# A change to a kernel

A Trainium2 kernel in Tile for eight cores. Each change is traced through the code before it is run; then its result is given, and at the end why.

## The inputs

From the reference program:

~~~python
kernel_name = 'mk_prb_d1_jaxref_r2_8f5806'
_drawn_inputs = setup_float32
def setup_float32(seed: int=0):
    np.random.seed(seed)
    _w = jnp.asarray
    def _L0_attn_setup():
        import jax, jax.numpy as jnp
        import numpy as np
        D_MODEL = 512
        N_HEADS = 64
        D_HEAD = D_MODEL // N_HEADS
        B = 2
        S = 1024
        def _xavier(key, fan):
            lim = np.sqrt(6.0 / (2 * fan)).astype(np.float32)
            return jax.random.uniform(key, (fan, fan), dtype=jnp.float32, minval=-lim, maxval=lim)
        key = jax.random.key(0)
        ks = jax.random.split(key, 9)
        blim = 1.0 / np.sqrt(D_MODEL)
        def bias(k):
            return jax.random.uniform(k, (D_MODEL,), dtype=jnp.float32, minval=-blim, maxval=blim)
        return {'x': jax.random.normal(ks[0], (B, S, D_MODEL), dtype=jnp.float32), 'Wq': _xavier(ks[1], D_MODEL), 'bq': bias(ks[2]), 'Wk': _xavier(ks[3], D_MODEL), 'bk': bias(ks[4]), 'Wv': _xavier(ks[5], D_MODEL), 'bv': bias(ks[6]), 'Wo': _xavier(ks[7], D_MODEL), 'bo': jnp.zeros((D_MODEL,), dtype=jnp.float32), 'beta': jnp.zeros((1,), dtype=jnp.float32)}
    _L0_attn_in = _L0_attn_setup()
    def _L0_ffn_setup():
        import jax, jax.numpy as jnp
        import numpy as np
        FP8_MAX = 448.0
        key = jax.random.key(0)
        k_x, k_w, k_b = jax.random.split(key, 3)
        B, S, IN, OUT = (4, 4096, 512, 512)
        x = jax.random.normal(k_x, (B, S, IN), dtype=jnp.float32)
        w_fp32 = jax.random.normal(k_w, (OUT, IN), dtype=jnp.float32)
        weight_fp8 = w_fp32.astype(jnp.float8_e4m3fn).astype(jnp.float32)
        bias = jax.random.normal(k_b, (OUT,), dtype=jnp.float32)
        input_scale = jnp.ones((1,), dtype=jnp.float32)
        weight_scale = jnp.ones((1,), dtype=jnp.float32)
        return {'x': x, 'weight_fp8': weight_fp8, 'bias': bias, 'input_scale': input_scale, 'weight_scale': weight_scale}
    _L0_ffn_in = _L0_ffn_setup()
    _d = {'L0_attn_x': _L0_attn_in['x'], 'L0_attn_Wq': _L0_attn_in['Wq'], 'L0_attn_bq': _L0_attn_in['bq'], 'L0_attn_Wk': _L0_attn_in['Wk'], 'L0_attn_bk': _L0_attn_in['bk'], 'L0_attn_Wv': _L0_attn_in['Wv'], 'L0_attn_bv': _L0_attn_in['bv'], 'L0_attn_Wo': _L0_attn_in['Wo'], 'L0_attn_bo': _L0_attn_in['bo'], 'L0_attn_beta': _L0_attn_in['beta'], 'L0_ffn_weight_fp8': _L0_ffn_in['weight_fp8'], 'L0_ffn_bias': _L0_ffn_in['bias'], 'L0_ffn_input_scale': _L0_ffn_in['input_scale'], 'L0_ffn_weight_scale': _L0_ffn_in['weight_scale']}
    _x0 = _d['L0_attn_x']
    _d['L0_attn_x'] = jax.random.normal(jax.random.fold_in(jax.random.key(0), 1), (4, 2048, 512), dtype=_x0.dtype)
    del _x0
    return _d
def setup_float32(seed=0):
    import zlib
    import numpy as np
    out = dict(_drawn_inputs(seed))
    spreads = {'L0_attn_bo': (0.0, 0.8)}
    factors = {'L0_attn_Wq': 8.0,
     'L0_attn_bq': 24.819,
     'L0_attn_Wk': 8.0,
     'L0_attn_bk': 27.858,
     'L0_attn_Wv': 8.0,
     'L0_attn_bv': 8.0,
     'L0_attn_Wo': 8.0}
    for name, (base, spread) in spreads.items():
        noise = np.random.default_rng([zlib.crc32(name.encode()), seed]).standard_normal(out[name].shape)
        drawn = base * np.exp(spread * noise) if base else spread * noise
        out[name] = jnp.asarray(drawn.astype(out[name].dtype))
    for name, factor in factors.items():
        out[name] = (out[name] * factor).astype(out[name].dtype)
    return out
def setup_inputs():
    return {k: jnp.asarray(v).astype(jnp.bfloat16) for k, v in setup_float32(0).items()}
~~~

## The kernel

This version passes the check below.

~~~python
import ml_dtypes
import numpy as np
import concourse.bass as bass
from concourse import mybir
from concourse.libnrt import (
    PhysicalAddress,
    get_dma_mask_from_physical,
    logical_to_physical_core_id,
)
BF = mybir.dt.bfloat16
F32 = mybir.dt.float32
OP = mybir.AluOpType
AF = mybir.ActivationFunctionType
ET = mybir.EngineType
AX = mybir.AxisListType
U16 = mybir.dt.uint16
def input_shard_spec():
    return {"L0_attn_x": (("core_a", "core_b"), "hbm", None)}
def _consts():
    p = np.arange(128)
    t = np.zeros((128, 748), np.float32)
    head = (p[:, None] // 8) % 4
    t[:, 0:4] = head == np.arange(4)[None]
    t[:, 4:76] = (p[:, None] // 8) % 8 == (np.arange(72) // 9)[None]
    t[:, 76:108] = np.arange(32)[None] >= (p[:, None] % 32)
    t[:, 108:236] = np.eye(128)
    t[:, 236:748] = -1.0 * ((p[:, None] % 64) == (np.arange(512) // 8)[None])
    return t.astype(ml_dtypes.bfloat16)
def _peer(arm, rank):
    core = arm.logical - arm.logical % 8 + rank
    phys = logical_to_physical_core_id(core, arm.node_id_4)
    pa = PhysicalAddress.from_phys(phys, node_id=arm.node_id_4)
    return pa, get_dma_mask_from_physical(arm.pa.phys, pa.phys)
def _mask_between(arm, src, dst):
    base = arm.logical - arm.logical % 8
    s = logical_to_physical_core_id(base + src, arm.node_id_4)
    d = logical_to_physical_core_id(base + dst, arm.node_id_4)
    return get_dma_mask_from_physical(s, d)
def kernel(tc, ins, outs):
    from contextlib import ExitStack
    nc = tc.nc
    x = ins["L0_attn_x"]
    W = {n: ins["L0_attn_W" + n] for n in "qkvo"}
    W["f"] = ins["L0_ffn_weight_fp8"]
    out = outs[0]
    NB = 8
    V, A, G, PE = nc.vector, nc.scalar, nc.gpsimd, nc.tensor
    def bc(ap, shape):
        return ap.broadcast_to(shape)
    es = ExitStack()
    with es:
        P1 = es.enter_context(tc.tile_pool(name="p1", bufs=1))
        Q2 = es.enter_context(tc.tile_pool(name="q2", bufs=2))
        PT = es.enter_context(tc.tile_pool(name="pt", bufs=1, space=bass.MemoryType.PSUM))
        PW = es.enter_context(tc.tile_pool(name="pw", bufs=1, space=bass.MemoryType.PSUM))
        PX = es.enter_context(tc.tile_pool(name="px", bufs=1, space=bass.MemoryType.PSUM))
        PS = es.enter_context(tc.tile_pool(name="ps", bufs=3, space=bass.MemoryType.PSUM))
        PO = es.enter_context(tc.tile_pool(name="po", bufs=1, space=bass.MemoryType.PSUM))
        ph1 = ExitStack()
        R1 = ph1.enter_context(tc.tile_pool(name="r1", bufs=1))
        R2 = ph1.enter_context(tc.tile_pool(name="r2", bufs=2))
        R3 = ph1.enter_context(tc.tile_pool(name="r3", bufs=3))
        es.enter_context(tc.manual_schedule())
        x_sb = P1.tile([128, NB, 512], BF, name="x_sb")
        xr = x.rearrange("o (b p) d -> p (o b) d", p=128)
        WT = {n: P1.tile([128, 4, 512], BF, name="wt_" + n) for n in "kqvfo"}
        def load_x(eng, b, n):
            eng.dma_start(x_sb[:, b : b + n, :], xr[:, b : b + n, :])
        def load_w(n):
            nc.sync.dma_start_transpose(WT[n][:], W[n][:, :])
        load_x(nc.sync, 0, 1)
        load_w("k")
        load_x(A, 1, 1)
        table = nc.inline_tensor(_consts(), name="ctab")
        cst = P1.tile([128, 748], BF, name="cst")
        nc.sync.dma_start(cst[:], table[:])
        load_w("q")
        load_x(nc.sync, 4, 2)
        load_x(nc.sync, 6, 2)
        load_w("v")
        mask4 = P1.tile([128, 4], F32, name="mask4")
        smask = cst[:, 4:76]
        causal = cst[:, 76:108]
        ident = cst[:, 108:236]
        headneg = cst[:, 236:748]
        warm = P1.tile([128, 1], F32, name="warm")
        ones = P1.tile([1, 128], BF, name="ones")
        mhalf = P1.tile([128, 2], F32, name="mhalf")
        zero = P1.tile([128, 512], BF, name="zero")
        V.memset(warm[:], 0.0)
        V.memset(zero[:], 0.0)
        V.memset(ones[:], 1.0)
        V.memset(mhalf[:], -0.5)
        first = P1.tile([1, 128], BF, name="first")
        V.memset(first[:], 0.0)
        V.memset(first[:, 0:1], -1.0)
        A.activation(warm[:], warm[:], AF.Exp)
        load_x(A, 2, 2)
        idle = PW.tile([128, 512], F32, name="w")
        def spin(n):
            for _ in range(n):
                PE.matmul(idle[:], zero[:, 0:128], zero[:], start=True, stop=True)
        rows = R1.tile([1, 3, 512], BF, name="rows")
        for i, n in enumerate("kqv"):
            G.dma_start(rows[:, i, :], ins["L0_attn_b" + n][:].unsqueeze(0))
        scal = P1.tile([128, 4], BF, name="scal")
        for i, n in enumerate(("L0_attn_beta", "L0_ffn_input_scale", "L0_ffn_weight_scale")):
            G.dma_start(scal[:, i : i + 1], ins[n][:].unsqueeze(0).broadcast_to([128, 1]))
        be = P1.tile([128, 1], F32, name="be")
        sw = P1.tile([128, 1], F32, name="sw")
        rin = P1.tile([128, 1], F32, name="rin")
        rbc = R1.tile([128, 2, 512], BF, name="rbc")
        crow = P1.tile([128, 512], F32, name="crow")
        vbd = [P1.tile([128, 2, 4, 4, 144], BF, name=f"vbd{i}") for i in range(2)]
        carry = P1.tile([128, 4, 72], BF, name="carry")
        csend = P1.tile([128, 4, 72], BF, name="csend")
        out_sb = x_sb
        mv = P1.tile([128, NB, 2], F32, name="mv")
        st6 = P1.tile([128, NB, 6], F32, name="st6")
        pk = P1.tile([128, NB, 2], F32, name="pk")
        pky = P1.tile([128, NB, 2], F32, name="pky")
        vep = P1.tile([128, NB], F32, name="vep")
        MAG = float(1.5 * 2 ** 14)
        xnT, xqT, qT, kT, xns, xqs = {}, {}, {}, {}, {}, {}
        def stats(b):
            V.bn_stats(st6[:, b, :], x_sb[:, b, :])
            V.bn_aggr(mv[:, b, :], st6[:, b, :])
        def scales(b):
            bs = slice(b, b + 2)
            V.tensor_scalar(vep[:, bs], mv[:, bs, 1], 1e-5, None, OP.add)
            G.tensor_tensor(pk[:, bs, 0], vep[:, bs], mhalf[:], OP.pow)
        def offsets(b):
            bs = slice(b, b + 2)
            V.scalar_tensor_tensor(pk[:, bs, 1], mv[:, bs, 0], -1.0, pk[:, bs, 0], OP.mult, OP.mult)
        def center(b):
            A.activation(xns[b // 2][:, b % 2, :], x_sb[:, b, :], AF.Identity, bias=pk[:, b, 1:2], scale=pk[:, b, 0:1])
            G.memset(xns[b // 2][:, b % 2, 0:1], 1.0)
        def new_xn(pr):
            xns[pr] = R2.tile([128, 2, 512], BF, name="xn")
            xnT[pr] = R3.tile([128, 2, 4, 128], BF, name="xnT")
        def flip_xn(pr):
            nc.sync.dma_start_transpose(xnT[pr][:].rearrange("p b k t -> p (b k) t"), xns[pr][:].rearrange("p b d -> p (b d)"))
        ys = {}
        def quant(b):
            ys[b] = R2.tile([128, 512], F32, name="y")
            A.activation(ys[b][:], x_sb[:, b, :], AF.Identity, bias=pky[:, b, 1:2], scale=pky[:, b, 0:1])
        def quant2(b):
            pr, j = b // 2, b % 2
            if j == 0:
                xqs[pr] = R2.tile([128, 2, 512], BF, name="xq")
            xq = xqs[pr][:, j, :]
            hi = ys[b][:].bitcast(U16).rearrange("p (n two) -> p n two", two=2)[:, :, 1]
            V.tensor_scalar(xq.bitcast(U16), hi, 8.0, None, OP.add)
            V.tensor_scalar(xq.bitcast(U16), xq.bitcast(U16), 0xFFF0, None, OP.bitwise_and)
            V.tensor_scalar(xq, xq, MAG, MAG, OP.add, OP.subtract)
            V.tensor_scalar(xq, xq, 448.0, -448.0, OP.min, OP.max)
            if j:
                flip_to(xqT, xqs, "xqT", pr, (0, 1))
        wbs, fps = {}, {}
        def fold_row(n):
            fps[n] = PS.tile([128, 512], F32, name="s")
            PE.matmul(fps[n][:], ones[:], WT[n][0:1, 0, :], start=True, stop=True, skip_group_check=True)
            wbs[n] = R2.tile([128, 512], BF, name="wb")
            A.copy(wbs[n][:], fps[n][:])
        def fold_bias(i, n):
            PE.matmul(fps[n][:], first[:], rows[:, i, :], start=False, stop=True, skip_group_check=True)
        def fold_sub(n):
            for k in range(1, 4):
                V.tensor_tensor(WT[n][:, k, :], WT[n][:, k, :], wbs[n][:], OP.subtract)
            V.tensor_tensor(WT[n][:, 0, :], WT[n][:, 0, :], fps[n][:], OP.subtract)
        v_sb = P1.tile([128, NB, 4, 16, 9], BF, name="v_sb")
        sall = P1.tile([128, NB, 4, 4, 72], BF, name="sall")
        acc = PO.tile([128, 2, 512], F32, name="o")
        run = acc[:, 0, 0:288].rearrange("p (g e) -> p g e", e=72)
        acx = PX.tile([128, 512], F32, name="x")
        loc = [a[:, 0:432].rearrange("p (g j e) -> p g j e", g=2, j=3) for a in (acc[:, 1, :], acx[:])]
        kx, qx, kps, qps, ms, mTs, zs = {}, {}, {}, {}, {}, {}, {}
        def proj(n, b):
            ps = PS.tile([128, 512], F32, name="s")
            for k in (1, 2, 3, 0):
                PE.matmul(ps[:], xnT[b // 2][:, b % 2, k, :], WT[n][:, k, :], start=(k == 1), stop=(k == 0), skip_group_check=True)
            return ps
        def peak_k(b):
            ms[b] = R3.tile([128, 128], BF, name="m")
            V.tensor_reduce(ms[b][:, 0:64], kps[b][:].rearrange("p (h d) -> p h d", d=8), AX.X, OP.max)
        def peak_q(b):
            V.tensor_reduce(ms[b][:, 64:128], qps[b][:].rearrange("p (h d) -> p h d", d=8), AX.X, OP.max)
        def turn(b):
            mps = PT.tile([128, 128], BF, name="t")
            PE.transpose(mps[:], ms[b][:], ident)
            mTs[b] = R3.tile([128, 128], BF, name="mT")
            A.copy(mTs[b][:], mps[:])
        def expo(b):
            pr, j = b // 2, b % 2
            if j == 0:
                kx[pr] = R3.tile([128, 2, 512], BF, name="kx")
                qx[pr] = R2.tile([128, 2, 512], BF, name="qx")
            PE.matmul(kps[b][:], mTs[b][0:64, :], headneg[0:64, :], start=False, stop=True, skip_group_check=True)
            PE.matmul(qps[b][:], mTs[b][64:128, :], headneg[64:128, :], start=False, stop=True, skip_group_check=True)
            A.activation(kx[pr][:, j, :], kps[b][:], AF.Exp, scale=be[:])
        def expo_q(b):
            pr, j = b // 2, b % 2
            A.activation(qx[pr][:, j, :], qps[b][:], AF.Exp, scale=be[:])
        def sums(b):
            pr, j = b // 2, b % 2
            k3 = kx[pr][:, j, :].rearrange("p (h d) -> p h d", d=8)
            if b == NB - 1:
                zs[b] = R2.tile([128, 16, 4], F32, name="z1")
                V.tensor_reduce(zs[b][:].rearrange("p a h -> p (a h)"), k3, AX.X, OP.add)
                return
            z4 = R2.tile([128, 64, 4], F32, name="z4")
            z2 = R2.tile([128, 64, 2], F32, name="z2")
            zs[b] = R2.tile([128, 16, 4], F32, name="z1")
            G.tensor_tensor(z4[:], k3[:, :, 0:4], k3[:, :, 4:8], OP.add)
            G.tensor_tensor(z2[:], z4[:, :, 0:2], z4[:, :, 2:4], OP.add)
            G.tensor_tensor(zs[b][:].rearrange("p a h -> p (a h)"), z2[:, :, 0], z2[:, :, 1], OP.add)
        def invert(b):
            with nc.allow_low_precision(reason="one weight per key, in numerator and denominator alike"):
                V.reciprocal(v_sb[:, b, :, :, 8], zs[b][:].rearrange("p a h -> p h a"))
        vps = {}
        def project_v(b, ks):
            if ks[0] == 1:
                vps[b] = PW.tile([128, 64, 8], F32, name="w")
            for k in ks:
                PE.matmul(vps[b][:].rearrange("p (h a) d -> p h a d", h=4), xnT[b // 2][:, b % 2, k, :], WT["v"][:, k, :].rearrange("p (a h d) -> p h a d", h=4, d=8), start=(k == 1), stop=(k == 0))
        def values(b):
            vv = v_sb[:, b, :, :, :].rearrange("p h a e -> p (h a) e")
            V.tensor_tensor(vv[:, :, 0:8], vps[b][:], bc(vv[:, :, 8:9], [128, 64, 8]), OP.mult)
        def states(b):
            pr, jb = b // 2, b % 2
            for j in (3, 0, 1, 2) if b == NB - 1 else range(4):
                n = 32 * j + 32
                for g in range(4):
                    for u in range(2):
                        a = 4 * g + 2 * u
                        rr = slice(64 * u, 64 * u + 64)
                        dst = loc[g // 2][rr, g % 2, j, :] if j < 3 else run[rr, g, :]
                        st = (j == 0 and g % 2 == 0) if j < 3 else (b == 0 and g == 0)
                        PE.matmul(dst.rearrange("p (i h e) -> p i h e", i=2, h=4), kx[pr][0:n, jb, 32 * a : 32 * a + 64], v_sb[0:n, b, :, a : a + 2, :].rearrange("p h i e -> p i h e"), start=st, stop=True, skip_group_check=True)
        def keep(b):
            A.copy(sall[:, b + 1, :, 3, :] if b < NB - 1 else csend[:], run)
            for gp in range(2):
                A.copy(sall[:, b, 2 * gp : 2 * gp + 2, 0:3, :], loc[gp])
        def flip_to(d, s, nm, pr, js):
            if 0 in js:
                d[pr] = P1.tile([128, 2, 4, 128], BF, name=f"{nm}{pr}")
            sl = slice(js[0], js[-1] + 1)
            nc.sync.dma_start_transpose(d[pr][:, sl, :, :].rearrange("p b k t -> p (b k) t"), s[pr][:, sl, :].rearrange("p b d -> p (b d)"))
        def flip(b):
            pr, j = b // 2, b % 2
            if pr < 3 and j == 0:
                return
            js = (j,) if pr == 3 else (0, 1)
            flip_to(kT, kx, "kT", pr, js)
            flip_to(qT, qx, "qT", pr, js)
        PD = es.enter_context(tc.tile_pool(name="pd", bufs=1, space=bass.MemoryType.DRAM))
        vd = [PD.tile([256, 576], BF, name=f"vd{i}") for i in range(4)]
        def drain(pr):
            nc.sync.dma_start(vd[pr][:].rearrange("(b p) f -> p b f", p=128), v_sb[:, 2 * pr : 2 * pr + 2, :, :, :].rearrange("p b h a e -> p b (h a e)"))
        def fill(pr):
            t = vbd[pr % 2]
            for h in range(4):
                nc.sync.dma_start(
                    t[32 * h : 32 * h + 32, :, :, h, :].rearrange("p b j f -> p (b j) f"),
                    vd[pr][:].rearrange("(q s) (h f) -> h s q f", s=32, f=144)[h],
                )
        pts, kbds = {}, {}
        def widen(b):
            pr, pj = b // 2, b % 2
            kbds[b] = Q2.tile([128, 16, 4, 32], BF, name="kbd")
            for h in range(4):
                src = kT[pr][:, pj, :, :].rearrange("p g (j s) -> p (g j) s", s=32)
                if h < 3:
                    V.tensor_scalar(kbds[b][:, :, h, :], src, mask4[:, h : h + 1], None, OP.mult)
                else:
                    A.activation(kbds[b][:, :, h, :], src, AF.Copy, scale=mask4[:, h : h + 1])
        def tidy(b):
            V.tensor_tensor(sall[:, b, :, 3, :], sall[:, b, :, 3, :], carry[:], OP.add)
            f = sall[:, b, :, :, :].rearrange("p g j e -> p (g j) e")
            V.tensor_tensor(f, f, bc(smask.unsqueeze(1), [128, 16, 72]), OP.mult)
        def scores(b):
            pr, pj = b // 2, b % 2
            sc = [PS.tile([128, 16, 32], F32, name="s") if i < 3 else (PX if b else PT).tile([128, 16, 32], F32, name="x" if b else "t") for i in range(4)]
            for g in range(4):
                for j in range(4):
                    for i in range(4):
                        rr = slice(32 * i, 32 * i + 32)
                        PE.matmul(sc[i][:, 4 * g + j, :], kbds[b][rr, 4 * g + j, :, :].rearrange("p h s -> p (h s)"), qT[pr][rr, pj, g, 32 * j : 32 * j + 32], start=True, stop=True)
            pts[b] = [Q2.tile([128, 16, 32], BF, name=f"pt{i}") for i in range(4)]
            return sc
        def pour(b, sc, i):
            A.copy(pts[b][i][:], sc[i][:])
        def gate(b, i):
            (G if i < 2 else V).tensor_tensor(pts[b][i][:], pts[b][i][:], bc(causal.unsqueeze(1), [128, 16, 32]), OP.mult)
        def local(b, ob, first):
            pr, pj = b // 2, b % 2
            for i in range(4):
                for g in range(4):
                    a = 4 * g + i
                    for j in range(4):
                        PE.matmul(ob[32 * j : 32 * j + 32, i // 2, 72 * g + 36 * (i % 2) : 72 * g + 36 * (i % 2) + 36].rearrange("p (h e) -> p h e", e=9), pts[b][i][:, 4 * g + j, :], vbd[pr % 2][:, pj, j, :, 9 * a : 9 * a + 9], start=(first and g == 0 and i % 2 == 0), stop=True, skip_group_check=True)
        def past(b, ob, first):
            pr, pj = b // 2, b % 2
            for g in range(4):
                for u in range(2):
                    rr = slice(64 * u, 64 * u + 64)
                    PE.matmul(ob[:, u, 72 * g : 72 * g + 72], qT[pr][rr, pj, g, :], sall[rr, b, g, 3, :], start=(first and g == 0), stop=True, skip_group_check=True)
            for g in range(4):
                for j in range(1, 4):
                    for u in range(2):
                        rr = slice(64 * u, 64 * u + 64)
                        cs = slice(32 * j, 32 * j + 32)
                        PE.matmul(ob[cs, u, 72 * g : 72 * g + 72], qT[pr][rr, pj, g, cs], sall[rr, b, g, j - 1, :], start=False, stop=True, skip_group_check=True, tile_position=(64 * u, 32 * j))
        def normalize(b, ob):
            o_sb = Q2.tile([128, 4, 128], BF, name="o_sb")
            rd = Q2.tile([128, 2, 32], F32, name="rd")
            of = ob[:, :, 0:288].rearrange("p u (q e) -> p u q e", e=9)
            V.reciprocal(rd[:], of[:, :, :, 8])
            on = o_sb[:].rearrange("p g (i f) -> p g i f", i=4)
            for u in range(2):
                V.tensor_tensor(
                    on[:, :, 2 * u : 2 * u + 2, :].rearrange("p g i (h d) -> p g (i h) d", d=8),
                    ob[:, u, 0:288].rearrange("p (g q e) -> p g q e", g=4, e=9)[:, :, :, 0:8],
                    bc(rd[:, u, :].rearrange("p (g q) -> p g q", g=4).unsqueeze(3), [128, 4, 8, 8]), OP.mult)
            return o_sb
        def ffn(b):
            pr, pj = b // 2, b % 2
            fo = PW.tile([128, 512], F32, name="w")
            for k in range(4):
                PE.matmul(fo[:], xqT[pr][:, pj, k, :], WT["f"][:, k, :], start=(k == 0), stop=False)
            return fo
        def turn_o(b, o_sb):
            tps = PT.tile([128, 4, 128], BF, name="t")
            for g in range(4):
                PE.transpose(tps[:, g, :], o_sb[:, g, :], ident)
            oT = Q2.tile([128, 4, 128], BF, name="oT")
            A.copy(oT[:], tps[:])
            return oT
        def finish(b, fo, oT):
            for k in range(4):
                PE.matmul(fo[:], oT[:, k, :], WT["o"][:, k, :], start=False, stop=(k == 3))
            V.tensor_tensor(out_sb[:, b, :], fo[:], xc[:, b, :], OP.add)
        spin(12)
        stats(0)
        stats(1)
        scales(0)
        G.memset(vbd[0][:].bitcast(F32), 0.0)
        G.memset(vbd[1][:].bitcast(F32), 0.0)
        new_xn(0)
        fold_row("k")
        for b in range(2):
            V.tensor_scalar(xns[0][:, b, :], x_sb[:, b, :], mv[:, b, 0:1], pk[:, b, 0:1], OP.subtract, OP.mult)
            V.memset(xns[0][:, b, 0:1], 1.0)
            tp = PS.tile([128, 4, 128], BF, name="s")
            for k in range(4):
                PE.transpose(tp[:, k, :], xns[0][:, b, 128 * k : 128 * k + 128], ident)
            A.copy(xnT[0][:, b, :, :], tp[:])
        fold_bias(0, "k")
        spin(3)
        fold_sub("k")
        A.activation(be[:], scal[:, 0:1], AF.Exp)
        for t in range(NB + 2):
            on = t < NB
            if t in (1, 2):
                c = 2 * t + 2
                stats(c)
                stats(c + 1)
                scales(c)
            if on:
                kps[t] = proj("k", t)
                peak_k(t)
                if t == 0:
                    fold_row("q")
                    fold_bias(1, "q")
                    fold_sub("q")
                    stats(2)
                    stats(3)
                    scales(2)
                qps[t] = proj("q", t)
            if t == 8:
                widen(0)
            if 0 <= t - 1 < NB:
                invert(t - 1)
            if on:
                peak_q(t)
            if t == 0:
                fold_row("v")
            if 0 <= t - 2 < NB:
                states(t - 2)
            if 0 <= t - 1 < NB:
                project_v(t - 1, (1, 2))
            if on:
                turn(t)
            if 0 <= t - 1 < NB:
                project_v(t - 1, (3, 0))
            if t == 0:
                fold_bias(2, "v")
            if on:
                expo(t)
                expo_q(t)
                sums(t)
            if 0 <= t - 2 < NB:
                keep(t - 2)
            if 0 <= t - 1 < NB:
                values(t - 1)
            if t == 8:
                widen(1)
                sc = scores(0)
            for b in {2: (0,), 3: (1,), 4: (2, 3), 5: (4, 5), 6: (6, 7)}.get(t, ()):
                quant2(b)
            if t == 0:
                fold_sub("v")
                offsets(0)
                offsets(2)
                V.tensor_tensor(sw[:], scal[:, 1:2], scal[:, 2:3], OP.mult)
                V.reciprocal(rin[:], scal[:, 1:2])
                V.tensor_scalar(pky[:, 0:4, :], pk[:, 0:4, :], rin[:], None, OP.mult)
                V.tensor_copy(mask4[:], cst[:, 0:4])
                G.memset(carry[:], 0.0)
                G.memset(sall[:, 0, :, 3, :], 0.0)
            if t in (1, 2):
                c = 2 * t + 2
                offsets(c)
                V.tensor_scalar(pky[:, c : c + 2, :], pk[:, c : c + 2, :], rin[:], None, OP.mult)
            if t < 3:
                new_xn(t + 1)
                center(2 * t + 2)
                center(2 * t + 3)
                flip_xn(t + 1)
            if t == 0:
                load_w("f")
                load_w("o")
            if t == 2:
                for i, n in enumerate(("L0_attn_bo", "L0_ffn_bias")):
                    G.dma_start(rbc[:, i, :], ins[n][:].unsqueeze(0).broadcast_to([128, 512]))
            if t == 3:
                V.tensor_scalar(WT["f"][:], WT["f"][:], sw[:], None, OP.mult)
                G.tensor_tensor(crow[:], rbc[:, 0, :], rbc[:, 1, :], OP.add)
            for b in {1: (0,), 2: (1,), 3: (2, 3), 4: (4, 5), 5: (6, 7)}.get(t, ()):
                quant(b)
            if on:
                flip(t)
            if t >= 2 and t % 2 == 0:
                drain(t // 2 - 1)
            if t == 4:
                fill(0)
            if t == 5:
                fill(1)
            if t == 8:
                for i in range(2):
                    pour(0, sc, i)
        xc = x_sb
        ph1.close()
        PR = es.enter_context(tc.tile_pool(name="pr", bufs=1, reuse_waits="tile"))
        recv = PR.tile([128, 7, NB, 512], BF, name="recv")
        outf = out.rearrange("n (h b p) d -> n h p b d", p=128, b=NB)
        def ship(b):
            for arm in tc.SwitchCoreId([ET.Pool, ET.SP], n=128):
                r = arm.logical % 8
                if r:
                    pa, m = _peer(arm, 0)
                    cc.remote_dma(recv[:, r - 1, b, :], out_sb[:, b, :], remote_sem=cc.sems[1 + b], pid=pa.pnc, routing_id=pa.rid, dma_engine_mask=m)
                else:
                    n = sum(bin(_mask_between(arm, s, 0)).count("1") for s in range(1, 8))
                    nc.sync.dma_start(outf[0, 0, :, b, :], out_sb[:, b, :])
                    cc.wait_inc(cc.sems[1 + b], n, acquire=[recv[:, :, b, :]])
                    for s in range(1, 8):
                        nc.sync.dma_start(outf[s // 2, s % 2, :, b, :], recv[:, s - 1, b, :])
        pour(0, sc, 2)
        pour(0, sc, 3)
        for i in range(4):
            gate(0, i)
        fo = ffn(0)
        cc = es.enter_context(tc.collective(replica_groups=[list(range(8))], shared_outs=[carry[:], recv[:]], sems=9))
        for arm in tc.SwitchCoreId([ET.Pool], n=128):
            r = arm.logical % 8
            if r % 2 == 0:
                pa, m = _peer(arm, r + 1)
                cc.remote_dma(carry[:], csend[:], remote_sem=cc.sems[0], pid=pa.pnc, routing_id=pa.rid, dma_engine_mask=m)
            else:
                cc.wait_inc(cc.sems[0], bin(_mask_between(arm, r - 1, r)).count("1"), acquire=[carry[:]])
        for b in range(NB + 1):
            on, more = b < NB, b + 1 < NB
            if b:
                oT = turn_o(b - 1, o_sb)
                if on:
                    pour(b, sc, 2)
                    pour(b, sc, 3)
                if more:
                    widen(b + 1)
                    tidy(b + 1)
                if on:
                    gate(b, 2)
                    gate(b, 3)
            if on:
                ob = PO.tile([128, 2, 512], F32, name="o")
            if b:
                if on:
                    past(b, ob, True)
                finish(b - 1, fo, oT)
            if on:
                local(b, ob, b == 0)
                if b == 0:
                    sc = scores(1)
                    tidy(0)
                    past(b, ob, False)
                    tidy(1)
                G.tensor_tensor(x_sb[:, b, :], x_sb[:, b, :], crow[:], OP.add)
            if b in (1, 3):
                fill(2 + b // 2)
            if b:
                ship(b - 1)
            if more and b:
                sc = scores(b + 1)
            if on:
                o_sb = normalize(b, ob)
                if b:
                    fo = ffn(b)
            if more:
                for i in range(2):
                    pour(b + 1, sc, i)
                    gate(b + 1, i)
~~~

## The check

Each version is built for the chip and then run in the instruction-level simulator with its race detector on. The run must end, and the outputs must be finite and agree with the reference within bounds. A version can fail by a data race, a semaphore race, a deadlock, NaN or inf, wrong values, a read of memory that it has not written, or a refusal by the build. The simulator fills memory that was never written with NaN and refuses most reads of bytes that still belong to an earlier tile. Tile gives a tile its slot at its first write; tiles of one tag take their slots in the order in which the code first writes them, while other ready work may be reordered; a deadlock over slots is found when the kernel is built.

## Change 1, to the kernel above

~~~diff
--- before.py
+++ after.py
@@ -56,6 +56,8 @@
         PX = es.enter_context(tc.tile_pool(name="px", bufs=1, space=bass.MemoryType.PSUM))
         PS = es.enter_context(tc.tile_pool(name="ps", bufs=3, space=bass.MemoryType.PSUM))
         PO = es.enter_context(tc.tile_pool(name="po", bufs=1, space=bass.MemoryType.PSUM))
+        K2 = es.enter_context(tc.tile_pool(name="k2", bufs=2))
+        K3 = es.enter_context(tc.tile_pool(name="k3", bufs=3))
         ph1 = ExitStack()
         R1 = ph1.enter_context(tc.tile_pool(name="r1", bufs=1))
         R2 = ph1.enter_context(tc.tile_pool(name="r2", bufs=2))
@@ -142,20 +144,27 @@
             nc.sync.dma_start_transpose(xnT[pr][:].rearrange("p b k t -> p (b k) t"), xns[pr][:].rearrange("p b d -> p (b d)"))
         ys = {}
         def quant(b):
-            ys[b] = R2.tile([128, 512], F32, name="y")
-            A.activation(ys[b][:], x_sb[:, b, :], AF.Identity, bias=pky[:, b, 1:2], scale=pky[:, b, 0:1])
-        def quant2(b):
-            pr, j = b // 2, b % 2
-            if j == 0:
+            if b % 2 == 0:
+                ys[b // 2] = R2.tile([128, 2, 512], F32, name="y")
+            A.activation(ys[b // 2][:, b % 2, :], x_sb[:, b, :], AF.Identity, bias=pky[:, b, 1:2], scale=pky[:, b, 0:1])
+        def quant_steps():
+            for pr in range(4):
                 xqs[pr] = R2.tile([128, 2, 512], BF, name="xq")
-            xq = xqs[pr][:, j, :]
-            hi = ys[b][:].bitcast(U16).rearrange("p (n two) -> p n two", two=2)[:, :, 1]
-            V.tensor_scalar(xq.bitcast(U16), hi, 8.0, None, OP.add)
-            V.tensor_scalar(xq.bitcast(U16), xq.bitcast(U16), 0xFFF0, None, OP.bitwise_and)
-            V.tensor_scalar(xq, xq, MAG, MAG, OP.add, OP.subtract)
-            V.tensor_scalar(xq, xq, 448.0, -448.0, OP.min, OP.max)
-            if j:
+                xq = xqs[pr][:].rearrange("p b d -> p (b d)")
+                hi = ys[pr][:].rearrange("p b d -> p (b d)").bitcast(U16).rearrange("p (n two) -> p n two", two=2)[:, :, 1]
+                V.tensor_scalar(xq.bitcast(U16), hi, 8.0, None, OP.add)
+                yield
+                V.tensor_scalar(xq.bitcast(U16), xq.bitcast(U16), 0xFFF0, None, OP.bitwise_and)
+                yield
+                V.tensor_scalar(xq, xq, MAG, MAG, OP.add, OP.subtract)
+                yield
+                V.tensor_scalar(xq, xq, 448.0, -448.0, OP.min, OP.max)
                 flip_to(xqT, xqs, "xqT", pr, (0, 1))
+                yield
+        steps = quant_steps()
+        def requant(n):
+            for _ in range(n):
+                next(steps)
         wbs, fps = {}, {}
         def fold_row(n):
             fps[n] = PS.tile([128, 512], F32, name="s")
@@ -181,20 +190,20 @@
                 PE.matmul(ps[:], xnT[b // 2][:, b % 2, k, :], WT[n][:, k, :], start=(k == 1), stop=(k == 0), skip_group_check=True)
             return ps
         def peak_k(b):
-            ms[b] = R3.tile([128, 128], BF, name="m")
+            ms[b] = K3.tile([128, 128], BF, name="m")
             V.tensor_reduce(ms[b][:, 0:64], kps[b][:].rearrange("p (h d) -> p h d", d=8), AX.X, OP.max)
         def peak_q(b):
             V.tensor_reduce(ms[b][:, 64:128], qps[b][:].rearrange("p (h d) -> p h d", d=8), AX.X, OP.max)
         def turn(b):
             mps = PT.tile([128, 128], BF, name="t")
             PE.transpose(mps[:], ms[b][:], ident)
-            mTs[b] = R3.tile([128, 128], BF, name="mT")
+            mTs[b] = K3.tile([128, 128], BF, name="mT")
             A.copy(mTs[b][:], mps[:])
         def expo(b):
             pr, j = b // 2, b % 2
             if j == 0:
-                kx[pr] = R3.tile([128, 2, 512], BF, name="kx")
-                qx[pr] = R2.tile([128, 2, 512], BF, name="qx")
+                kx[pr] = K3.tile([128, 2, 512], BF, name="kx")
+                qx[pr] = K2.tile([128, 2, 512], BF, name="qx")
             PE.matmul(kps[b][:], mTs[b][0:64, :], headneg[0:64, :], start=False, stop=True, skip_group_check=True)
             PE.matmul(qps[b][:], mTs[b][64:128, :], headneg[64:128, :], start=False, stop=True, skip_group_check=True)
             A.activation(kx[pr][:, j, :], kps[b][:], AF.Exp, scale=be[:])
@@ -205,12 +214,12 @@
             pr, j = b // 2, b % 2
             k3 = kx[pr][:, j, :].rearrange("p (h d) -> p h d", d=8)
             if b == NB - 1:
-                zs[b] = R2.tile([128, 16, 4], F32, name="z1")
+                zs[b] = K2.tile([128, 16, 4], F32, name="z1")
                 V.tensor_reduce(zs[b][:].rearrange("p a h -> p (a h)"), k3, AX.X, OP.add)
                 return
-            z4 = R2.tile([128, 64, 4], F32, name="z4")
-            z2 = R2.tile([128, 64, 2], F32, name="z2")
-            zs[b] = R2.tile([128, 16, 4], F32, name="z1")
+            z4 = K2.tile([128, 64, 4], F32, name="z4")
+            z2 = K2.tile([128, 64, 2], F32, name="z2")
+            zs[b] = K2.tile([128, 16, 4], F32, name="z1")
             G.tensor_tensor(z4[:], k3[:, :, 0:4], k3[:, :, 4:8], OP.add)
             G.tensor_tensor(z2[:], z4[:, :, 0:2], z4[:, :, 2:4], OP.add)
             G.tensor_tensor(zs[b][:].rearrange("p a h -> p (a h)"), z2[:, :, 0], z2[:, :, 1], OP.add)
@@ -237,8 +246,9 @@
                         dst = loc[g // 2][rr, g % 2, j, :] if j < 3 else run[rr, g, :]
                         st = (j == 0 and g % 2 == 0) if j < 3 else (b == 0 and g == 0)
                         PE.matmul(dst.rearrange("p (i h e) -> p i h e", i=2, h=4), kx[pr][0:n, jb, 32 * a : 32 * a + 64], v_sb[0:n, b, :, a : a + 2, :].rearrange("p h i e -> p i h e"), start=st, stop=True, skip_group_check=True)
+        def keep_run(b):
+            A.copy(sall[:, b + 1, :, 3, :] if b < NB - 1 else csend[:], run)
         def keep(b):
-            A.copy(sall[:, b + 1, :, 3, :] if b < NB - 1 else csend[:], run)
             for gp in range(2):
                 A.copy(sall[:, b, 2 * gp : 2 * gp + 2, 0:3, :], loc[gp])
         def flip_to(d, s, nm, pr, js):
@@ -359,55 +369,47 @@
         spin(3)
         fold_sub("k")
         A.activation(be[:], scal[:, 0:1], AF.Exp)
-        for t in range(NB + 2):
-            on = t < NB
+        slots = {3: (2, 2), 4: (1, 2), 5: (1, 2), 6: (1, 2), 7: (2, 1)}
+        for t in range(NB):
             if t in (1, 2):
                 c = 2 * t + 2
                 stats(c)
                 stats(c + 1)
                 scales(c)
-            if on:
-                kps[t] = proj("k", t)
-                peak_k(t)
-                if t == 0:
-                    fold_row("q")
-                    fold_bias(1, "q")
-                    fold_sub("q")
-                    stats(2)
-                    stats(3)
-                    scales(2)
-                qps[t] = proj("q", t)
-            if t == 8:
-                widen(0)
-            if 0 <= t - 1 < NB:
+            kps[t] = proj("k", t)
+            peak_k(t)
+            if t == 0:
+                fold_row("q")
+                fold_bias(1, "q")
+                fold_sub("q")
+                stats(2)
+                stats(3)
+                scales(2)
+            qps[t] = proj("q", t)
+            peak_q(t)
+            if t:
                 invert(t - 1)
-            if on:
-                peak_q(t)
+            requant(slots.get(t, (0, 0))[0])
             if t == 0:
                 fold_row("v")
-            if 0 <= t - 2 < NB:
+            if t >= 2:
                 states(t - 2)
-            if 0 <= t - 1 < NB:
-                project_v(t - 1, (1, 2))
-            if on:
-                turn(t)
-            if 0 <= t - 1 < NB:
-                project_v(t - 1, (3, 0))
-            if t == 0:
+            if t:
+                project_v(t - 1, (1,))
+            turn(t)
+            if t:
+                project_v(t - 1, (2, 3, 0))
+            else:
                 fold_bias(2, "v")
-            if on:
-                expo(t)
-                expo_q(t)
-                sums(t)
-            if 0 <= t - 2 < NB:
+            expo(t)
+            expo_q(t)
+            if t:
+                values(t - 1)
+            sums(t)
+            if t >= 2:
+                keep_run(t - 2)
                 keep(t - 2)
-            if 0 <= t - 1 < NB:
-                values(t - 1)
-            if t == 8:
-                widen(1)
-                sc = scores(0)
-            for b in {2: (0,), 3: (1,), 4: (2, 3), 5: (4, 5), 6: (6, 7)}.get(t, ()):
-                quant2(b)
+            requant(slots.get(t, (0, 0))[1])
             if t == 0:
                 fold_sub("v")
                 offsets(0)
@@ -436,19 +438,33 @@
             if t == 3:
                 V.tensor_scalar(WT["f"][:], WT["f"][:], sw[:], None, OP.mult)
                 G.tensor_tensor(crow[:], rbc[:, 0, :], rbc[:, 1, :], OP.add)
-            for b in {1: (0,), 2: (1,), 3: (2, 3), 4: (4, 5), 5: (6, 7)}.get(t, ()):
+            for b in {1: (0,), 2: (1,), 3: (2, 3), 4: (4, 5), 5: (6,), 6: (7,)}.get(t, ()):
                 quant(b)
-            if on:
-                flip(t)
+            if t == 6:
+                widen(0)
+            flip(t)
             if t >= 2 and t % 2 == 0:
                 drain(t // 2 - 1)
             if t == 4:
                 fill(0)
             if t == 5:
                 fill(1)
-            if t == 8:
-                for i in range(2):
-                    pour(0, sc, i)
+        invert(7)
+        project_v(7, (1, 2, 3, 0))
+        states(6)
+        keep_run(6)
+        keep(6)
+        values(7)
+        drain(3)
+        states(7)
+        widen(1)
+        keep_run(7)
+        sc = scores(0)
+        for i in range(4):
+            pour(0, sc, i)
+            V.tensor_tensor(pts[0][i][:], pts[0][i][:], bc(causal.unsqueeze(1), [128, 16, 32]), OP.mult)
+        keep(7)
+        fo = ffn(0)
         xc = x_sb
         ph1.close()
         PR = es.enter_context(tc.tile_pool(name="pr", bufs=1, reuse_waits="tile"))
@@ -466,11 +482,6 @@
                     cc.wait_inc(cc.sems[1 + b], n, acquire=[recv[:, :, b, :]])
                     for s in range(1, 8):
                         nc.sync.dma_start(outf[s // 2, s % 2, :, b, :], recv[:, s - 1, b, :])
-        pour(0, sc, 2)
-        pour(0, sc, 3)
-        for i in range(4):
-            gate(0, i)
-        fo = ffn(0)
         cc = es.enter_context(tc.collective(replica_groups=[list(range(8))], shared_outs=[carry[:], recv[:]], sems=9))
         for arm in tc.SwitchCoreId([ET.Pool], n=128):
             r = arm.logical % 8
~~~

### Trace

1. The hunks in order.
   - Pools: new SBUF pools `K2` (bufs 2) and `K3` (bufs 3) open before `ph1`.
   - Quantization: the `y` tile becomes `[128, 2, 512]` F32, one per pair. `quant2` becomes the generator `quant_steps`, advanced by `requant(n)`.
   - `peak_k`, `turn`, `expo` and `sums`: tags `m`, `mT`, `kx`, `qx`, `z4`, `z2`, `z1` move to `K2`/`K3`.
   - `keep` is split into `keep_run` and `keep`.
   - The loop runs `range(NB)` with a table `slots`. `invert`, `project_v`, `values` and `sums` change places.
   - `quant(6)` and `quant(7)` fall in trips 5 and 6, and `widen(0)` goes to trip 6.
   - A straight-line tail follows with the last blocks, `scores(0)`, its pours and gates, and `ffn(0)`.
   - The old gates, pours and `ffn(0)` after `ship` are removed.

2. Space. After `ph1.close()` the new pools stay open.
   - `K3` holds 3·(256+256+2048) = 7680 bytes per partition. `K2` holds 2·(2048+1024+512+256) = 7680. Together they take 15360.
   - The large `P1` tiles come to about 106 KB: `x_sb` 8192, `WT` 20480, `vbd` 18432, `v_sb` 9216, `sall` 18432, the twelve flipped tiles 24576, `crow` 2048, constants and small tiles.
   - `Q2` takes 20992 and `recv` takes 7·8·512·2 = 57344.
   - The total is about 200 KB (decimal) against about 208 KiB, which leaves about 12 KB. Phase 1's `R` pools need less than `recv`. Space closes.

3. PSUM. `PT`, `PW` and `PX` take one bank each, `PS` three and `PO` two, which makes eight, and the new pools add none. `scores(0)` takes three `s` slots, after `kps[7]` and `qps[7]` are consumed by `expo(7)` and `expo_q(7)`. Its fourth tile takes tag `t`, free after `turn(7)` copies `mps`. `ffn(0)` takes tag `w` after `values(7)` has read `vps[7]`. None of these waits for a later instruction.

4. Running state. Does `states(7)` overwrite sums that have not been copied out? The tail writes `states(6)`, `keep_run(6)`, `keep(6)`, `values(7)`, then `states(7)`. `keep_run(6)` copies `run` into `sall[:, 7, :, 3, :]` and `keep(6)` copies `loc` first. Then `keep_run(7)` fills `csend`, which the collective sends later. `keep(7)` reads `loc` before `acc`'s slot goes to `ob`, and before `scores(1)` takes tag `x`. The split keeps every copy between its two writers.

5. Values. `values(t - 1)` multiplies `vps` by column 8 of `v_sb`, which `invert(t - 1)` wrote earlier in the same trip from the `zs` of the previous trip. `states(t - 2)` reads values finished one trip before. For block 7, `invert(7)`, `project_v(7, (1, 2, 3, 0))`, `values(7)` and `states(7)` come in that order. `project_v` opens its tile on `ks[0] == 1` in both the split and the whole form. `drain(3)` follows `values(7)`, and `fill(3)` is in the output loop at b = 3.

6. `widen(0)` in trip 6 reads `kT[0]`, flipped in trip 1, and `mask4`, written in trip 0. Its `kbd` tile is the first of two, and `widen(1)` takes the second. `scores(0)` reads the first. Nothing is read early here.

7. The generator's counts. Each pair has four `yield`s, so four pairs need 16 calls of `next`. `slots` gives trip 3 2+2 = 4, and trips 4, 5, 6 and 7 three each. The sum is 4+12 = 16, so no `StopIteration` is raised and all four `flip_to` calls are reached. The total is right; the placing of each call is a separate question.

8. Placing. Within a trip both `requant` calls stand before `for b in {1: (0,), 2: (1,), 3: (2, 3), 4: (4, 5), 5: (6,), 6: (7,)}.get(t, ())`. A first step of pair `pr` reads all of `ys[pr]`, since `hi` is made from `ys[pr][:].rearrange("p b d -> p (b d)")`, both halves.
   - Trip 3: calls 1–4, pair 0. `quant(0)` and `quant(1)` ran in trips 1 and 2, so this is good.
   - Trip 4: calls 5–7, pair 1 steps 1–3. `quant(2)` and `quant(3)` ran in trip 3, so this is good.
   - Trip 5: calls 8–10, pair 1's last step, then pair 2 steps 1–2. `quant(4)` and `quant(5)` ran in trip 4, so this is good.
   - Trip 6: call 11 is pair 2 step 3, from the first entry of `(1, 2)`. Calls 12 and 13 come from the second entry: call 12 is pair 2's clamp and flip, and call 13 is pair 3 step 1.

9. Is `ys[3]` complete at call 13? `quant(6)` in trip 5 creates it and writes `ys[3][:, 0, :]`. `quant(7)`, the only writer of `ys[3][:, 1, :]`, stands in trip 6's quant loop, after `requant(slots.get(t, (0, 0))[1])`. So the `V.tensor_scalar(xq.bitcast(U16), hi, 8.0, None, OP.add)` of call 13 reads 512 F32 columns that the code has not yet written. The name exists, so Python raises no error.

10. Could the dependency tracking put the write first? Dependencies follow traced order. With the read traced before the write, the tracking gives a write-after-read edge, which makes `quant(7)` wait for the read. `manual_schedule` does not turn that around. So the early read is fixed on every schedule, not a chance ordering.

11. What do those bytes hold? Tag `y` has two slots, so `ys[3]` takes the slot of `ys[1]`, released after call 5 in trip 4. The second half still holds block 3's normalized rows, from the earlier tile. The simulator refuses most reads of bytes that still belong to an earlier tile. Without that refusal, block 7 would be quantized from block 3's rows, a wrong-value failure; the refusal is met first.

12. Remaining places. The gates of block 0 move from GpSimd to Vector for i < 2, on SBUF bf16 operands, which is legal. The quant chain over 1024 columns keeps its operand types. The tail's `pour(0, sc, i)` reads PSUM on ScalarE, which may read it.

13. Forecast: pools, banks, running state and the generator's total all close. Call 13, in trip 6, reads the half of `ys[3]` that `quant(7)` writes only later in that trip. The fault is certain on every schedule and should appear as a read of bytes still owned by the earlier `y` tile.

Verdict before the run: it reads memory that it has not written, or goes out of bounds (chance of passing: 3 in 100).

### Result

The version read memory that it had not written, or went out of bounds.

~~~text
concourse.bass_interp.WorkerFailure: Worker process crashed during simulation: 1 (exit code 1), 2 (exit code 1), 3 (exit code 1), 4 (exit code 1), 5 (exit code 1), 6 (exit code 1), 7 (exit code 1), 8 (exit code 1)
Worker 1 raised RuntimeError: Attempt to read data for sbuf tensor y_703 (id: 96) accessed memory that's potentially conflicting with
- y_538 (line 148, id: 77)
(The other workers' errors are in this exception's `raised`, and on stderr.)
~~~

## Trying a fix

Step 9 found this fault, and step 11 its slot: `y_703` is `ys[3]`, and `y_538`, from line 148, is `ys[1]`. The repair must put `quant(7)` before call 13. Trip 5 does so beside `quant(6)`, and `slots` stays as it is.

~~~diff
--- before.py
+++ after.py
@@ -439,5 +439,5 @@
                 V.tensor_scalar(WT["f"][:], WT["f"][:], sw[:], None, OP.mult)
                 G.tensor_tensor(crow[:], rbc[:, 0, :], rbc[:, 1, :], OP.add)
-            for b in {1: (0,), 2: (1,), 3: (2, 3), 4: (4, 5), 5: (6,), 6: (7,)}.get(t, ()):
+            for b in {1: (0,), 2: (1,), 3: (2, 3), 4: (4, 5), 5: (6, 7)}.get(t, ()):
                 quant(b)
             if t == 6:
~~~

Both halves of `ys[3]` are then written in trip 5, after call 5 in trip 4 has released the slot, and its `pky` columns date from trip 2. Call 13 in trip 6 reads only written bytes. The total of 16 calls, the tile sizes and the slot order are unchanged. The remaining risk is a second fault in the rearranged tail, which the crash may have hidden; its copies and slots appear to close. Chance of passing: 88 in 100.

The patched version passed the check.

The pass confirms that `quant(7)` in trip 5 cures the fault, and that no second fault in the rearranged tail fails the check; the patched version was not run on a chip. It gives up one small part of the change, `quant(7)` in trip 6. Another place, untried, is `slots`: `6: (1, 1), 7: (2, 2)` keeps 16 calls and moves call 13 to trip 7, after `quant(7)`.

## Why change 1 failed

The deciding rule, that most reads of bytes still owned by an earlier tile are refused, this Vector read among them, is the check's own. In the kernel before the change each block had its own `y` tile, and `quant2(7)` in trip 6 followed `quant(7)` in trip 5.

A chip (not run) would be harmed too: by the code, block 7's FFN input would be quantized from block 3's rows.

The trace in hindsight. Step 9 decided it, on the count of step 8, and steps 7 and 11 hold as well.

One figure is off: step 2's "leaves about 12 KB". The unpadded tiles sum to 106024 + 15360 + 20992 + 57344 = 199720 bytes, which leaves about 13 KB; the check still closes.

Step 10's claim about `manual_schedule` rests on builder behaviour not printed; the refused read agrees with it. The patched version's pass settles, for this check, the doubts on space, PSUM, running state and the moved tail.

To carry over. When per-block work becomes a generator advanced by a per-trip count, number the calls trip by trip and check that every half of the now pair-wide tile is written before the call that first reads it; a correct total of calls does not show this.
